# A change to a kernel

A Trainium2 kernel in Tile for eight cores. Each change is traced through the code before it is run; then its result is given, and at the end why.

## The inputs

From the reference program:

~~~python
kernel_name = 'mk_seq_postln_d1_jaxref_r2_29f903'
_drawn_inputs = setup_float32
def setup_float32(seed: int=0):
    np.random.seed(seed)
    _w = jnp.asarray
    def _L0_attn_setup():
        import jax, jax.numpy as jnp
        import numpy as np
        B, S, D = (8, 2048, 512)
        H, DK, DV, L = (8, 64, 64, 128)
        key = jax.random.key(0)
        ks = jax.random.split(key, 6)
        x = jax.random.normal(ks[0], (B, S, D), dtype=jnp.float32)
        sd = 1.0 / np.sqrt(D)
        Wq = jax.random.normal(ks[1], (D, H * DK), dtype=jnp.float32) * sd
        Wk = jax.random.normal(ks[2], (D, H * DK), dtype=jnp.float32) * sd
        Wv = jax.random.normal(ks[3], (D, H * DV), dtype=jnp.float32) * sd
        betas = jax.random.normal(ks[4], (1, H, 1, DV), dtype=jnp.float32)
        Wo = jax.random.normal(ks[5], (H * DV, D), dtype=jnp.float32) * (1.0 / np.sqrt(H * DV))
        return {'x': x, 'Wq': Wq, 'Wk': Wk, 'Wv': Wv, 'betas': betas, 'Wo': Wo}
    _L0_attn_in = _L0_attn_setup()
    def _L0_ffn_setup():
        import jax, jax.numpy as jnp
        import numpy as np
        EPS = 1e-05
        def _quantize(W):
            gamma = jnp.mean(jnp.abs(W))
            return jnp.clip(jnp.round(W / (gamma + EPS)), -1.0, 1.0)
        key = jax.random.key(0)
        k_x, k_w1, k_b1, k_w2, k_b2 = jax.random.split(key, 5)
        n_embd = 512
        d_ff = 4 * n_embd
        B, S = (4, 2048)
        bound1 = 1.0 / np.sqrt(n_embd)
        bound2 = 1.0 / np.sqrt(d_ff)
        x = jax.random.normal(k_x, (B, S, n_embd), dtype=jnp.float32)
        W1 = jax.random.uniform(k_w1, (d_ff, n_embd), jnp.float32, -bound1, bound1)
        b1 = jax.random.uniform(k_b1, (d_ff,), jnp.float32, -bound1, bound1)
        W2 = jax.random.uniform(k_w2, (n_embd, d_ff), jnp.float32, -bound2, bound2)
        b2 = jax.random.uniform(k_b2, (n_embd,), jnp.float32, -bound2, bound2)
        return {'x': x, 'W1': W1, 'b1': b1, 'W2': W2, 'b2': b2}
    _L0_ffn_in = _L0_ffn_setup()
    _d = {'L0_attn_x': _L0_attn_in['x'], 'L0_attn_Wq': _L0_attn_in['Wq'], 'L0_attn_Wk': _L0_attn_in['Wk'], 'L0_attn_Wv': _L0_attn_in['Wv'], 'L0_attn_betas': _L0_attn_in['betas'], 'L0_attn_Wo': _L0_attn_in['Wo'], 'L0_ffn_W1': _L0_ffn_in['W1'], 'L0_ffn_b1': _L0_ffn_in['b1'], 'L0_ffn_W2': _L0_ffn_in['W2'], 'L0_ffn_b2': _L0_ffn_in['b2']}
    _x0 = _d['L0_attn_x']
    _d['L0_attn_x'] = jax.random.normal(jax.random.fold_in(jax.random.key(0), 1), (8, 1024, 512), dtype=_x0.dtype)
    del _x0
    return _d
def setup_float32(seed=0):
    import zlib
    import numpy as np
    out = dict(_drawn_inputs(seed))
    spreads = {}
    factors = {'L0_ffn_b1': 43.484, 'L0_ffn_b2': 64.0}
    for name, (base, spread) in spreads.items():
        noise = np.random.default_rng([zlib.crc32(name.encode()), seed]).standard_normal(out[name].shape)
        drawn = base * np.exp(spread * noise) if base else spread * noise
        out[name] = jnp.asarray(drawn.astype(out[name].dtype))
    for name, factor in factors.items():
        out[name] = (out[name] * factor).astype(out[name].dtype)
    return out
def setup_inputs():
    return {k: jnp.asarray(v).astype(jnp.bfloat16) for k, v in setup_float32(0).items()}
~~~

## The kernel

This version passes the check below.

~~~python
from concourse import bass, mybir
from concourse.masks import make_identity
from concourse.libnrt import PhysicalAddress, logical_to_physical_core_id
from concourse.replica_groups import get_dma_mask_from_physical
BF = mybir.dt.bfloat16
F32 = mybir.dt.float32
ALU = mybir.AluOpType
ACT = mybir.ActivationFunctionType
AX = mybir.AxisListType
ENG = mybir.EngineType
GROUPS = [list(range(8))]
MESH = ("core_a", "core_b", "hbm")
EPS = 1e-5
def input_shard_spec():
    return {
        "L0_attn_x": (MESH, None, None),
        "L0_ffn_W1": (MESH, None),
        "L0_ffn_W2": (None, MESH),
    }
def kernel(tc, ins, outs):
    nc = tc.nc
    x, out = ins["L0_attn_x"], outs[0]
    W1, W2 = ins["L0_ffn_W1"], ins["L0_ffn_W2"]
    b1, b2, betas = ins["L0_ffn_b1"], ins["L0_ffn_b2"], ins["L0_attn_betas"]
    NCH, D, NH = 8, 512, 8
    from contextlib import ExitStack
    with ExitStack() as es:
        const = es.enter_context(tc.sbuf_pool(name="const", bufs=1))
        work = es.enter_context(tc.sbuf_pool(name="work", bufs=2))
        stat = es.enter_context(tc.sbuf_pool(name="stat", bufs=4))
        dram = es.enter_context(tc.tile_pool(name="dram", bufs=1, space=bass.MemoryType.DRAM))
        ps = es.enter_context(tc.psum_pool(name="ps", bufs=1))
        def mm_ps():
            return ps.tile([128, 512], F32, name="mm", bufs=7)
        def tr_ps():
            t = ps.tile([128, 8, 128], BF, name="mm", bufs=7)
            return t
        xn = const.tile([128, NCH, D], BF, name="xn")
        xr = x.rearrange("o (c p) d -> p (o c) d", p=128)
        w1s = const.tile([128, 2, 512], BF, name="w1s")
        w2s = const.tile([128, 4, 256], BF, name="w2s")
        wq = const.tile([128, 4, 512], BF, name="wq")
        wk = const.tile([128, 4, 512], BF, name="wk")
        wv = const.tile([128, 4, 512], BF, name="wv")
        wo = const.tile([128, 4, 512], BF, name="wo")
        for i in range(2):
            if i == 0:
                nc.sync.dma_start(out=xn[:, 0, :], in_=xr[:, 0, :])
                nc.scalar.dma_start(out=xn[:, 1, :], in_=xr[:, 1, :])
            else:
                nc.sync.dma_start(out=xn[:, 2:4, :], in_=xr[:, 2:4, :])
            sl = slice(i * 256, i * 256 + 256)
            nc.sync.dma_start(out=wk[:, :, sl], in_=ins["L0_attn_Wk"].rearrange("(k p) n -> p k n", p=128)[:, :, sl])
        for w, nm in ((wq, "Wq"),):
            for i in range(2):
                sl = slice(i * 256, i * 256 + 256)
                nc.sync.dma_start(out=w[:, :, sl], in_=ins["L0_attn_" + nm].rearrange("(k p) n -> p k n", p=128)[:, :, sl])
        g2 = const.tile([2, 256], BF, name="g2")
        nc.scalar.dma_start(out=g2[:].rearrange("q (j d) -> q j d", j=4), in_=betas.rearrange("o (j q) l d -> (o l q) j d", q=2))
        b1n = const.tile([16, 128], BF, name="b1n")
        b2b = const.tile([128, 512], BF, name="b2b")
        nc.sync.dma_start(out=wv[:], in_=ins["L0_attn_Wv"].rearrange("(k p) n -> p k n", p=128))
        nc.sync.dma_start(out=xn[:, 4:8, :], in_=xr[:, 4:8, :])
        nc.sync.dma_start(out=w1s[:], in_=W1.rearrange("(t p) d -> p t d", p=128))
        nc.sync.dma_start(out=w2s[:], in_=W2.rearrange("(t p) f -> p t f", p=128))
        nc.sync.dma_start(out=wo[:], in_=ins["L0_attn_Wo"].rearrange("(k p) n -> p k n", p=128))
        nc.sync.dma_start(out=b1n[:], in_=b1.rearrange("(t p) -> t p", p=128))
        nc.sync.dma_start(out=b2b[:], in_=b2.rearrange("(o d) -> o d", o=1).to_broadcast([128, 512]))
        nc.scalar.preload_act_table_set("natural_log_exp_and_others")
        wz = const.tile([128, 512], BF, name="wz")
        nc.vector.memset(wz[:], 0.0)
        ident = const.tile([128, 128], BF, name="ident")
        make_identity(nc, ident[:])
        ones = const.tile([128, 128], F32, name="ones")
        nc.vector.memset(ones[:], 1.0)
        sel = const.tile([128, 4, 128], BF, name="sel")
        def selectors():
            for q in range(2):
                r = slice(q * 64, q * 64 + 64)
                nc.vector.tensor_copy(out=sel[r], in_=ident[r, q * 64:q * 64 + 4].unsqueeze(2).to_broadcast([64, 4, 128]))
            nc.vector.tensor_copy(out=sel2[:], in_=ident[0:2, 0:2].unsqueeze(2).to_broadcast([2, 2, 64]))
            nc.vector.tensor_copy(out=self2[:], in_=ident[0:2, 0:2].unsqueeze(2).to_broadcast([2, 2, 128]))
        mneg = [const.tile([128, 128], BF, name=f"mneg{i}") for i in range(2)]
        vb = [const.tile([128, 8, 65], BF, name=f"vb{i}") for i in range(3)]
        v2b = [const.tile([128, 8, 65], BF, name=f"v2b{i}") for i in range(3)]
        for t in mneg:
            nc.gpsimd.memset(t[:], 0.0)
        for t in vb + v2b:
            nc.gpsimd.memset(t[:, :, 64:65], 1.0)
        z0l = const.tile([1, 128], BF, name="z0l")
        nc.vector.memset(z0l[:], 1.0)
        z0r = const.tile([1, 4, 65], BF, name="z0r")
        nc.vector.memset(z0r[:], 0.0)
        nc.vector.memset(z0r[:, :, 64:65], 1.0 / 64)
        joinm = {g: const.tile([128, 128], F32, name=f"joinm{g}") for g in (2, 4)}
        gmask = {g: const.tile([128, g], F32, name=f"gmask{g}") for g in (2, 4)}
        epst = const.tile([128, 1], F32, name="epst")
        nc.vector.memset(epst[:], EPS)
        for g, t in gmask.items():
            n = 128 // g
            nc.gpsimd.memset(t[:], 0.0)
            for i in range(g):
                nc.gpsimd.memset(t[i * n:i * n + n, i:i + 1], 1.0)
        def joins():
            for g, t in joinm.items():
                n = 128 // g
                s = stat.tile([128, n], F32, name=f"joins{g}", bufs=1)
                nc.vector.tensor_reduce(out=s[:], in_=ident[:].rearrange("p (b m) -> p m b", b=g), axis=AX.X, op=ALU.add)
                nc.vector.tensor_copy(out=t[:].rearrange("p (b m) -> p b m", b=g), in_=s[:].unsqueeze(1).to_broadcast([128, g, n]))
        gd = const.tile([128, 8, 64], BF, name="gd")
        gm = const.tile([128, 4, 65], F32, name="gm")
        nc.gpsimd.memset(gm[:], 1.0)
        sel2 = const.tile([2, 2, 64], BF, name="sel2")
        self2 = const.tile([2, 2, 128], BF, name="self2")
        gsg = const.tile([2, 2, 256], BF, name="gsg")
        ge = const.tile([2, 256], F32, name="ge")
        gq = const.tile([2, 2, 256], F32, name="gq")
        def gate_a():
            nc.vector.scalar_tensor_tensor(out=ge[:], in0=g2[:], scalar=-1.0, in1=g2[:], op0=ALU.mult, op1=ALU.min)
            nc.scalar.activation(ge[:], ge[:], ACT.Exp)
            nc.scalar.activation(ge[:], ge[:], ACT.Ln, bias=1.0)
        def gate_b():
            for i, sgn in enumerate((-1.0, 1.0)):
                nc.vector.tensor_scalar(out=gq[:, i], in0=g2[:], scalar1=sgn, scalar2=0.0, op0=ALU.mult, op1=ALU.max)
                nc.vector.tensor_tensor(out=gq[:, i], in0=gq[:, i], in1=ge[:], op=ALU.add)
            nc.scalar.activation(gsg[:], gq[:], ACT.Exp, scale=-1.0)
        def gates():
            p = mm_ps()
            for q in range(2):
                nc.tensor.matmul(p[:].rearrange("p (j q d) -> p j q d", q=2, d=64)[:, :, q, :], lhsT=self2[:, q, :], rhs=gsg[:, 1, :], start=q == 0, stop=q == 1, skip_group_check=True)
            nc.scalar.copy(out=gd[:].rearrange("p h d -> p (h d)"), in_=p[:])
            p = mm_ps()
            nc.tensor.matmul(p[:, 0:256], lhsT=sel2[:].rearrange("k a b -> k (a b)"), rhs=gsg[:, 0, :], start=True, stop=True)
            nc.scalar.copy(out=gm[:, :, 0:64], in_=p[:, 0:256].rearrange("p (a b) -> p a b", a=4))
        asum = const.tile([128, 2], F32, name="asum")
        asall = const.tile([128, 8, 2], F32, name="asall")
        wraw = const.tile([128, 2, 8, 128], BF, name="wraw")
        wqt = const.tile([128, 2, 1024], BF, name="wqt")
        wall = [const.tile([128, 8, 1024], BF, name=f"wall{i}") for i in range(2)]
        w1t = wall[0][:].rearrange("p r (c f) -> p r c f", c=4)
        w2t = wall[1][:].rearrange("p r (t d) -> p (r t) d", t=2)
        b1c = const.tile([128, 16], F32, name="b1c")
        def wprep_sum1():
            nc.vector.tensor_reduce(out=asum[:, 0:1], in_=w1s[:], axis=AX.XY, op=ALU.add, apply_absolute_value=True)
        def wprep_sum2():
            nc.vector.tensor_reduce(out=asum[:, 1:2], in_=w2s[:], axis=AX.XY, op=ALU.add, apply_absolute_value=True)
        def wprep_gather():
            with tc.collective(replica_groups=GROUPS, shared_outs=[asall[:]], sems=1) as cc:
                inc = cc.remote_dma_broadcast_einops(asall[:], asum[:], remote_sem=cc.sems[0], repeat="R p f -> S p R f")
                cc.wait_inc(cc.sems[0], inc, acquire=[asall[:]])
        def wprep_xpose(m, g):
            tp = tr_ps()
            for j in range(4):
                k = g * 4 + j
                if m == 0:
                    dc, ft = k // 2, k % 2
                    src = w1s[:, ft, dc * 128:(dc + 1) * 128]
                else:
                    ft, dc = k // 4, k % 4
                    src = w2s[:, dc, ft * 128:(ft + 1) * 128]
                nc.tensor.transpose(tp[:, j, :], src, ident[:])
            (nc.vector.tensor_copy if g else nc.scalar.copy)(out=wraw[:, m, g * 4:g * 4 + 4, :], in_=tp[:, 0:4, :])
        thr = const.tile([128, 2, 2], F32, name="thr")
        s2 = const.tile([128, 2], F32, name="s2")
        def wprep_s2():
            nc.vector.tensor_reduce(out=s2[:], in_=asall[:].rearrange("p r k -> p k r"), axis=AX.X, op=ALU.add)
        def wprep_thr():
            gps = mm_ps()
            nc.tensor.matmul(gps[:, 0:2], lhsT=ones[:], rhs=s2[:], start=True, stop=True)
            nc.vector.tensor_scalar(out=thr[:, 0, :], in0=gps[:, 0:2], scalar1=0.5 / (2048 * 512), scalar2=0.5 * EPS, op0=ALU.mult, op1=ALU.add)
            nc.vector.tensor_scalar(out=thr[:, 1, :], in0=thr[:, 0, :], scalar1=-1.0, scalar2=None, op0=ALU.mult)
            b1p = tr_ps()
            nc.tensor.transpose(b1p[:, 0, 0:16], b1n[:], ident[0:16, 0:16])
            nc.vector.tensor_copy(out=b1c[:], in_=b1p[:, 0, 0:16])
        def wprep_quant(m):
            src = wraw[:, m].rearrange("p a b -> p (a b)")
            nc.vector.tensor_scalar(out=wqt[:, m, :], in0=src, scalar1=thr[:, 0, m:m + 1], scalar2=None, op0=ALU.is_gt)
            tb = work.tile([128, 1024], BF, name="tb", bufs=1)
            nc.vector.tensor_scalar(out=tb[:], in0=src, scalar1=thr[:, 1, m:m + 1], scalar2=None, op0=ALU.is_lt)
            pool_op(nc.gpsimd.tensor_tensor, out=wqt[:, m, :], in0=wqt[:, m, :], in1=tb[:], op=ALU.subtract)
            with tc.collective(replica_groups=GROUPS, shared_outs=[wall[m][:]], sems=1) as cc:
                inc = cc.remote_dma_broadcast_einops(wall[m][:], wqt[:, m, :], remote_sem=cc.sems[0], repeat="R p f -> S p R f")
                cc.wait_inc(cc.sems[0], inc, acquire=[wall[m][:]])
        xT = const.tile([128, 4, 1024], BF, name="xT")
        qT = [const.tile([128, 4, 512], BF, name=f"qT{i}") for i in range(2)]
        kT = [const.tile([128, 4, 512], BF, name=f"kT{i}") for i in range(2)]
        y = xn
        yT = xT
        memp = ps.tile([128, 4, 65], F32, name="memp")
        class LN:
            def __init__(self, pre, dst, on_act):
                self.pre, self.dst, self.on_act = pre, dst, on_act
                st = stat.tile([128, 6], F32, name="bst")
                nc.vector.bn_stats(out=st[:], in_=pre)
                self.mv = stat.tile([128, 2], F32, name="bmv")
                nc.vector.bn_aggr(out=self.mv[:], in_=st[:])
            def rstd(self):
                self.rs = stat.tile([128, 1], F32, name="brs")
                nc.scalar.activation(self.rs[:], self.mv[:, 1:2], ACT.Ln, bias=epst[:])
                nc.scalar.activation(self.rs[:], self.rs[:], ACT.Exp, scale=-0.5)
            def apply(self):
                mv, rs = self.mv, self.rs
                if self.on_act:
                    nm = stat.tile([128, 1], F32, name="bnm")
                    nc.vector.tensor_scalar(out=nm[:], in0=mv[:, 0:1], scalar1=rs[:, 0:1], scalar2=-1.0, op0=ALU.mult, op1=ALU.mult)
                    nc.scalar.activation(self.dst, self.pre, ACT.Identity, bias=nm[:], scale=rs[:])
                else:
                    nc.vector.tensor_scalar(out=self.dst, in0=self.pre, scalar1=mv[:, 0:1], scalar2=rs[:, 0:1], op0=ALU.subtract, op1=ALU.mult)
        def xpose(c):
            evac = nc.vector.tensor_copy if c in (1, 3) else nc.scalar.copy
            tp = tr_ps()
            for k in range(4):
                nc.tensor.transpose(tp[:, k, :], xn[:, c, k * 128:(k + 1) * 128], ident[:])
            evac(out=xT[:, :, c * 128:(c + 1) * 128], in_=tp[:, 0:4, :])
        def project(half, which, pr, part=None):
            n = 512 if part is None else 256
            o = 0 if part is None else part * 256
            hs = slice(half * 512 + o, half * 512 + o + n)
            w, dst = (wk, kT[half]) if which else (wq, qT[half])
            p = mm_ps()
            for k in range(4):
                nc.tensor.matmul(p[:, 0:n], lhsT=w[:, k, pr * 128:(pr + 1) * 128], rhs=xT[:, k, hs], start=k == 0, stop=k == 3)
            if (which, pr, part) == (0, 3, None):
                nc.scalar.copy(out=dst[:, pr, 0:128], in_=p[:, 0:128])
                nc.scalar.copy(out=dst[:, pr, 128:n], in_=p[:, 128:n])
            else:
                nc.scalar.copy(out=dst[:, pr, o:o + n], in_=p[:, 0:n])
        pool_last = [None]
        def pool_op(fn, **kw):
            if pool_last[0] is None:
                pool_last[0] = fn(**kw)
            else:
                with tc.issue_after(pool_last[0].ins):
                    pool_last[0] = fn(**kw)
        def elu_a(k, which):
            src = (kT if which else qT)[k.c // 4][:, :, k.cs]
            e = work.tile([128, 4, 128], BF, name="elu", bufs=4)
            nc.vector.tensor_scalar(out=e[:], in0=src, scalar1=0.0, scalar2=None, op0=ALU.min)
            pos = None
            if k.c > 0:
                pos = work.tile([128, 4, 128], BF, name="pos", bufs=4)
                nc.vector.tensor_scalar(out=pos[:], in0=src, scalar1=0.0, scalar2=None, op0=ALU.max)
            k.elu[which] = src, e, pos
        def elu_b(k, which):
            e = k.elu[which][1]
            nc.scalar.activation(e[:], e[:], ACT.Exp)
        def elu_c(k, which):
            src, e, pos = k.elu[which]
            d = work.tile([128, 4, 128], BF, name="skT" if which else "sqT")
            if pos is None:
                nc.vector.scalar_tensor_tensor(out=d[:], in0=src, scalar=1.0, in1=e[:], op0=ALU.add, op1=ALU.max)
            else:
                pool_op(nc.gpsimd.tensor_tensor, out=d[:], in0=pos[:], in1=e[:], op=ALU.add)
            k.s[which] = d
        mem_prev = [None]
        class Chunk:
            pass
        def at_scores(k):
            c, half, cs = k.c, k.c // 4, k.cs
            k.mn = mneg[c % 2]
            S = [mm_ps() for q in range(2)]
            for pr in range(4):
                for q in range(2):
                    r = slice(q * 64, q * 64 + 64)
                    nc.tensor.matmul(S[q][:, pr * 128:pr * 128 + 128], lhsT=qT[half][r, pr, cs], rhs=kT[half][r, pr, cs], start=True, stop=True)
            for q in range(2):
                nc.vector.tensor_reduce(out=k.mn[:, q * 64:q * 64 + 4], in_=S[q][:].rearrange("p (a b) -> p a b", a=4), axis=AX.X, op=ALU.max, negate=True)
        def at_values(k):
            c = k.c
            p = mm_ps()
            for j in range(4):
                nc.tensor.matmul(p[:], lhsT=xT[:, j, c * 128:c * 128 + 128], rhs=wv[:, j, :], start=j == 0, stop=j == 3)
            k.v, k.v2 = vb[c % 3], v2b[c % 3]
            nc.scalar.copy(out=k.v[:, :, 0:64], in_=p[:].rearrange("p (h d) -> p h d", h=8))
            pool_op(nc.gpsimd.tensor_tensor, out=k.v2[:, :, 0:64], in0=k.v[:, :, 0:64], in1=gd[:], op=ALU.mult)
        def at_maxt(k):
            tp = tr_ps()
            nc.tensor.transpose(tp[:, 0, :], k.mn[:], ident[:])
            k.mT = work.tile([128, 128], BF, name="mT")
            nc.vector.tensor_copy(out=k.mT[:], in_=tp[:, 0, :])
        def at_skt(k):
            if k.c == NCH - 1:
                return
            tp = tr_ps()
            for pr in range(4):
                nc.tensor.transpose(tp[:, pr, :], k.s[1][:, pr, :], ident[:])
            k.sk = work.tile([128, 512], BF, name="sk")
            nc.vector.tensor_copy(out=k.sk[:], in_=tp[:, 0:4, :].rearrange("p a b -> p (a b)"))
        def at_probs(k):
            half, cs = k.c // 4, k.cs
            ST = [mm_ps() for q in range(2)]
            for pr in range(4):
                for q in range(2):
                    r = slice(q * 64, q * 64 + 64)
                    nc.tensor.matmul(ST[q][:, pr * 128:pr * 128 + 128], lhsT=kT[half][r, pr, cs], rhs=qT[half][r, pr, cs], start=pr == 0, stop=False, skip_group_check=True)
            for pr in range(4):
                for q in range(2):
                    r = slice(q * 64, q * 64 + 64)
                    nc.tensor.matmul(ST[q][:, pr * 128:pr * 128 + 128], lhsT=sel[r, pr, :], rhs=k.mT[r, :], start=False, stop=True, skip_group_check=True)
            k.PT = work.tile([128, 2, 512], BF, name="PT")
            for q in range(2):
                nc.scalar.activation(k.PT[:, q, :], ST[q][:], ACT.Exp, scale=0.125)
        def normed(dst, ps2, stname):
            for q in range(2):
                a3 = ps2[q][:, 0:260].rearrange("p (a b) -> p a b", b=65)
                ra = stat.tile([128, 4], F32, name=stname)
                nc.vector.reciprocal(out=ra[:], in_=a3[:, :, 64])
                nc.vector.tensor_tensor(out=dst[:, :, q, :], in0=a3[:, :, 0:64], in1=ra[:].unsqueeze(2).to_broadcast([128, 4, 64]), op=ALU.mult)
        def at_read(k):
            if k.c == 0:
                return
            mem = mem_prev[0]
            k.tA = work.tile([128, 4, 2, 64], BF, name="tA")
            A = [mm_ps() for q in range(2)]
            for pr in range(4):
                for q in range(2):
                    r = slice(q * 64, q * 64 + 64)
                    nc.tensor.matmul(A[q][:, pr * 65:pr * 65 + 65], lhsT=k.s[0][r, pr, :], rhs=mem[r, pr, :], start=True, stop=True)
            normed(k.tA, A, "ra")
        def at_write(k):
            if k.c == NCH - 1:
                return
            if k.c == 0:
                nc.tensor.matmul(memp[:].rearrange("p a b -> p (a b)"), lhsT=z0l[:], rhs=z0r[:].rearrange("p a b -> p (a b)"), start=True, stop=False, skip_group_check=True)
            for pr in range(4):
                for q in range(2):
                    h = 2 * pr + q
                    nc.tensor.matmul(memp[q * 64:q * 64 + 64, pr, :], lhsT=k.sk[:, h * 64:h * 64 + 64], rhs=k.v[:, h, :], start=False, stop=False, skip_group_check=True)
            mem = work.tile([128, 4, 65], BF, name="mem")
            nc.vector.tensor_tensor(out=mem[:], in0=memp[:], in1=gm[:], op=ALU.mult)
            mem_prev[0] = mem
        def at_local(k):
            B = [mm_ps() for q in range(2)]
            tB = work.tile([128, 4, 2, 64], BF, name="tB")
            for q in range(2):
                for pr in range(4):
                    nc.tensor.matmul(B[q][:, pr * 65:pr * 65 + 65], lhsT=k.PT[:, q, pr * 128:pr * 128 + 128], rhs=k.v2[:, 2 * pr + q, :], start=True, stop=True)
            normed(tB, B, "rb")
            k.att = k.tB = tB
        def at_sum(k):
            if k.c > 0:
                k.att = work.tile([128, 4, 2, 64], BF, name="att")
                if k.c < 6:
                    pool_op(nc.gpsimd.tensor_tensor, out=k.att[:], in0=k.tA[:], in1=k.tB[:], op=ALU.add)
                else:
                    nc.vector.tensor_tensor(out=k.att[:], in0=k.tA[:], in1=k.tB[:], op=ALU.add)
        def at_attt(k):
            tp = tr_ps()
            for pr in range(4):
                nc.tensor.transpose(tp[:, pr, :], k.att[:, pr].rearrange("p q d -> p (q d)"), ident[:])
            k.aT = work.tile([128, 4, 128], BF, name="aT")
            nc.scalar.copy(out=k.aT[:], in_=tp[:, 0:4, :])
        def at_out(k):
            p = mm_ps()
            on_pe = k.c in (1, 2)
            if on_pe:
                nc.tensor.matmul(p[:], lhsT=ident[:], rhs=xn[:, k.c, :], start=True, stop=False)
            for pr in range(4):
                nc.tensor.matmul(p[:], lhsT=k.aT[:, pr, :], rhs=wo[:, pr, :], start=not on_pe and pr == 0, stop=pr == 3)
            if not on_pe:
                r = work.tile([128, 512], F32, name="res")
                nc.vector.tensor_tensor(out=r[:], in0=p[:], in1=xn[:, k.c, :], op=ALU.add)
                p = r
            k.ln = LN(p[:], y[:, k.c, :], True)
        def at_rstd(k):
            k.ln.rstd()
        def at_norm(k):
            k.ln.apply()
        def at_yt(k):
            tp = tr_ps()
            for j in range(4):
                nc.tensor.transpose(tp[:, j, :], y[:, k.c, j * 128:(j + 1) * 128], ident[:])
            nc.scalar.copy(out=yT[:, :, k.c * 128:k.c * 128 + 128], in_=tp[:, 0:4, :])
        FG = [(0, 2), (2, 4), (4, 6), (6, 7), (7, 8)]
        hts, hps = {}, {}
        def ffn1(g, ft):
            c0, c1 = FG[g]
            n = (c1 - c0) * 128
            if ft == 0:
                hts[g] = work.tile([128, 16, 256], BF, name="hT")
            hT = hts[g]
            if n == 256:
                p = mm_ps()[:, 0:256]
            else:
                if ft % 4 == 0:
                    hps[g] = mm_ps()
                p = hps[g][:, ft % 4 * 128:ft % 4 * 128 + 128]
            for j in range(4):
                nc.tensor.matmul(p, lhsT=w1t[:, ft // 2, j, (ft % 2) * 128:(ft % 2) * 128 + 128], rhs=yT[:, j, c0 * 128:c1 * 128], start=j == 0, stop=j == 3, skip_group_check=n < 256)
            if n == 256:
                ffn1_act(hT, ft, n, p, ft % 2 == 0 or g < 2)
            elif ft % 4 == 3:
                for i in range(4):
                    ffn1_act(hT, ft - 3 + i, n, hps[g][:, i * 128:i * 128 + 128], ft != 7)
        def ffn1_act(hT, ft, n, p, on_act):
            if on_act:
                nc.scalar.activation(hT[:, ft, 0:n], p, ACT.Relu, bias=b1c[:, ft:ft + 1])
            else:
                nc.vector.tensor_scalar(out=hT[:, ft, 0:n], in0=p, scalar1=b1c[:, ft:ft + 1], scalar2=0.0, op0=ALU.add, op1=ALU.max)
        f2 = {}
        def ffn2_res(c):
            yb = work.tile([128, 512], BF, name="yb")
            pool_op(nc.gpsimd.tensor_tensor, out=yb[:], in0=y[:, c, :], in1=b2b[:], op=ALU.add)
            return yb
        def ffn2(c, part):
            g = [i for i, (a, b) in enumerate(FG) if a <= c < b][0]
            cs = slice((c - FG[g][0]) * 128, (c - FG[g][0]) * 128 + 128)
            hT = hts[g]
            if part == 0:
                f2[c, 1] = ffn2_res(c)
                f2[c] = mm_ps()
            p = f2[c]
            for ft in range(part * 4, part * 4 + 4):
                nc.tensor.matmul(p[:], lhsT=hT[:, ft, cs], rhs=w2t[:, ft, :], start=ft == 0, stop=ft == 15)
            if part < 3:
                return
            r = work.tile([128, 512], F32, name="res")
            nc.vector.tensor_tensor(out=r[:], in0=p[:], in1=f2[c, 1][:], op=ALU.add)
            o = work.tile([128, 512], BF, name="o", bufs=3)
            f2[c, 2] = o
            f2[c, 3] = LN(r[:], o[:], False)
        fl = Chunk()
        fl.s, fl.o = {}, {}
        UNITS = [(0, 64), (64, 32), (96, 32)]
        def ffn2_last(u, part):
            c = NCH - 1
            t0, n = UNITS[u]
            G, W = 128 // n, 4 * n
            t0 += (c - FG[-1][0]) * 128
            hT = hts[len(FG) - 1]
            if part == 0:
                if u == 0:
                    fl.yb = ffn2_res(c)
                fl.p = mm_ps()
                for g in range(G):
                    nc.tensor.matmul(fl.p[g * n:g * n + n, 0:W], lhsT=ident[:, UNITS[u][0]:UNITS[u][0] + n], rhs=fl.yb[:, g * W:g * W + W], start=True, stop=False, skip_group_check=True)
            p = fl.p
            for ft in range(part * 4, part * 4 + 4):
                for g in range(G):
                    nc.tensor.matmul(p[g * n:g * n + n, 0:W], lhsT=hT[:, ft, t0:t0 + n], rhs=w2t[:, ft, g * W:g * W + W], start=False, stop=ft == 15, skip_group_check=True)
            if part < 3:
                return
            st = stat.tile([128, 6], F32, name="bst")
            nc.vector.bn_stats(out=st[:], in_=p[:, 0:W])
            sm = stat.tile([128, 4, 6], F32, name="bsm")
            nc.vector.tensor_tensor(out=sm[:, 0:G, :], in0=st[:].unsqueeze(1).to_broadcast([128, G, 6]), in1=gmask[G][:].unsqueeze(2).to_broadcast([128, G, 6]), op=ALU.mult)
            fl.s[u] = p, sm
        def ffn2_last_join(u):
            G = 128 // UNITS[u][1]
            p, sm = fl.s[u]
            pm = mm_ps()
            for i in range(4):
                r = slice(i * 32, i * 32 + 32)
                nc.tensor.matmul(pm[r, 0:6 * G], lhsT=joinm[G][:, r], rhs=sm[:, 0:G, :].rearrange("p g s -> p (g s)"), start=True, stop=True)
            mv = stat.tile([128, 2], F32, name="bmv")
            nc.vector.bn_aggr(out=mv[:], in_=pm[:, 0:6 * G])
            rs = stat.tile([128, 1], F32, name="brs")
            nc.scalar.activation(rs[:], mv[:, 1:2], ACT.Ln, bias=epst[:])
            nc.scalar.activation(rs[:], rs[:], ACT.Exp, scale=-0.5)
            fl.s[u] = p, mv, rs
        def ffn2_last_norm(u):
            p, mv, rs = fl.s[u]
            n = UNITS[u][1]
            W = 4 * n
            o = work.tile([128, W], BF, name=f"oh{n}")[:]
            if u < 2:
                nm = stat.tile([128, 1], F32, name="bnm")
                nc.vector.tensor_scalar(out=nm[:], in0=mv[:, 0:1], scalar1=rs[:, 0:1], scalar2=-1.0, op0=ALU.mult, op1=ALU.mult)
                nc.scalar.activation(o, p[:, 0:W], ACT.Identity, bias=nm[:], scale=rs[:])
            else:
                nc.vector.tensor_scalar(out=o, in0=p[:, 0:W], scalar1=mv[:, 0:1], scalar2=rs[:, 0:1], op0=ALU.subtract, op1=ALU.mult)
            fl.o[u] = o
            if u == 2:
                send_last()
        def ffn_rstd(c):
            f2[c, 3].rstd()
        def ffn_norm(c):
            f2[c, 3].apply()
            send(c, f2[c, 2])
        recv = dram.tile([6, 7, 128, 512], BF, name="recv")
        recvs = const.tile([128, 7, 512], BF, name="recvs")
        recvh = const.tile([64, 7, 512], BF, name="recvh")
        recvq = dram.tile([2, 7, 32, 512], BF, name="recvq")
        outr = out.rearrange("b (c p) d -> c b p d", p=128)
        occ = [None]
        def send(c, o):
            cc = occ[0]
            for arm in tc.SwitchCoreId([ENG.Pool, ENG.SP], n=128):
                rank = arm.logical % 8
                root = logical_to_physical_core_id(arm.logical - rank, arm.node_id_4, trn_type="TRN2")
                if rank == 0:
                    nc.sync.dma_start(out=outr[c, 0], in_=o[:])
                    dst = recv[c] if c < 6 else recvs[:]
                    cc.wait_entry_barrier(synchronizes=[dst])
                    total = 0
                    for s in range(1, 8):
                        sp = logical_to_physical_core_id(arm.logical + s, arm.node_id_4, trn_type="TRN2")
                        total += bin(get_dma_mask_from_physical(sp, root)).count("1")
                    cc.wait_inc(cc.sems[c], total, acquire=[dst])
                    nc.sync.dma_start(out=outr[c, 1:8] if c < 6 else outr[c, 1:8].rearrange("b p d -> p b d"), in_=dst)
                else:
                    pa = PhysicalAddress.from_phys(root, node_id=arm.node_id_4)
                    cc.remote_dma(recv[c, rank - 1] if c < 6 else recvs[:, rank - 1, :], o[:], remote_sem=cc.sems[c], pid=pa.pnc, routing_id=pa.rid,
                                  dma_engine_mask=get_dma_mask_from_physical(arm.pa.phys, root))
        def send_last():
            cc, c = occ[0], NCH - 1
            for arm in tc.SwitchCoreId([ENG.Pool, ENG.SP, ENG.Activation], n=128):
                rank = arm.logical % 8
                root = logical_to_physical_core_id(arm.logical - rank, arm.node_id_4, trn_type="TRN2")
                if rank == 0:
                    total = 0
                    for s in range(1, 8):
                        sp = logical_to_physical_core_id(arm.logical + s, arm.node_id_4, trn_type="TRN2")
                        total += bin(get_dma_mask_from_physical(sp, root)).count("1")
                    queue = [nc.sync, nc.sync, nc.scalar]
                    rows = [outr[c][:, t0:t0 + n, :] for t0, n in UNITS]
                    for u, (_, n) in enumerate(UNITS):
                        queue[u].dma_start(out=rows[u][0].rearrange("t (g d) -> g t d", g=128 // n), in_=fl.o[u])
                    cc.wait_entry_barrier(synchronizes=[recvh[:], recvq[:]])
                    for u, (_, n) in enumerate(UNITS):
                        dst = recvq[u - 1] if u else recvh[:]
                        cc.wait_inc(cc.sems[c + u], total if u else total * 2, acquire=[dst])
                        queue[u].dma_start(out=rows[u][1:8] if u else rows[u][1:8].rearrange("b t d -> t b d"), in_=dst)
                else:
                    pa = PhysicalAddress.from_phys(root, node_id=arm.node_id_4)
                    for u, (_, n) in enumerate(UNITS):
                        if u:
                            parts = [(recvq[u - 1, rank - 1].rearrange("t (g d) -> g t d", g=4), fl.o[u])]
                        else:
                            parts = [(recvh[:, rank - 1, g * 256:g * 256 + 256], fl.o[u][g * n:g * n + n, :]) for g in range(2)]
                        for d, s in parts:
                            cc.remote_dma(d, s, remote_sem=cc.sems[c + u], pid=pa.pnc, routing_id=pa.rid,
                                          dma_engine_mask=get_dma_mask_from_physical(arm.pa.phys, root))
        ev = []
        chunks = [Chunk() for c in range(NCH)]
        for c, k in enumerate(chunks):
            k.c, k.cs, k.elu, k.s = c, slice((c % 4) * 128, (c % 4) * 128 + 128), {}, {}
        def at(t, fn, *a):
            ev.append((t, len(ev), fn, a))
        for c in range(NCH):
            k = chunks[c]
            if c > 0:
                for w, t in ((1, -3.2), (0, 0.3)):
                    if w == 1 and c == NCH - 1:
                        continue
                    for i, f in enumerate((elu_a, elu_b, elu_c)):
                        at(4 * c + t + (0, 0.5, 0.9)[i], f, k, w)
            for dt, fn in ((0 if c == 0 else -1.05, at_scores), (-0.7 if c == 4 else 0.2, at_values), (1.9, at_skt), (1.15, at_maxt), (3, at_probs), (3.1, at_read), (3.2, at_write),
                           (5.2, at_local), (5.45, at_sum), (8, at_attt), (9.3, at_out), (10 if c < 4 else 9.75, at_rstd), (11.05 if c == 1 else 10.4 if c < 4 else 10.2, at_norm), (12.05 if c == 1 else 12.2, at_yt)):
                at(4 * c + dt, fn, k)
        at(0.03, wprep_gather)
        at(0.25, xpose, 5)
        at(1.1, xpose, 6)
        at(2.5, xpose, 7)
        for i in range(4):
            at(1 if i == 0 else 3.6 + i, wprep_xpose, i // 2, i % 2)
        at(6.5, wprep_s2)
        at(36, joins)
        at(6.85, wprep_thr)
        at(7.6, wprep_quant, 0)
        at(11.5, wprep_quant, 1)
        for i in range(8):
            at(5.3 + 1.2 * i, project, 1, 1 - i // 4, i % 4)
        for g, t in enumerate((17.35, 25.2, 33.2, 41.2, 45.2)):
            c0, c1 = FG[g]
            for ft in range(16):
                at(t, ffn1, g, ft)
                t += 0.125 * (c1 - c0)
            for c in range(c0, c1):
                if c == NCH - 1:
                    for u, (_, n) in enumerate(UNITS):
                        for p in range(4):
                            if p == 3 and u > 0:
                                at(t, ffn2_last_join, u - 1)
                            at(t, ffn2_last, u, p)
                            t += n / 256
                        if u > 0:
                            at(t, ffn2_last_norm, u - 1)
                    at(t, ffn2_last_join, u)
                    at(t, ffn2_last_norm, u)
                    continue
                for p in range(4):
                    at(t, ffn2, c, p)
                    t += 0.5
                late = 0.5 if c >= 5 else 0
                at(t - 0.2 + late, ffn_rstd, c)
                at(t + 0.1 + late, ffn_norm, c)
        ev.sort(key=lambda e: e[:2])
        with tc.manual_schedule(engines={ENG.PE, ENG.Activation, ENG.DVE}):
            warm = mm_ps()
            for i in range(4):
                nc.tensor.matmul(warm[:], lhsT=wz[:, 0:128], rhs=wz[:], start=True, stop=True)
            xpose(0)
            xpose(1)
            nc.tensor.matmul(warm[:], lhsT=wz[:, 0:128], rhs=wz[:], start=True, stop=True)
            project(0, 1, 0, 0)
            project(0, 1, 1, 0)
            xpose(2)
            xpose(3)
            project(0, 1, 2, 0)
            project(0, 1, 3, 0)
            gate_a()
            gate_b()
            selectors()
            for pr in range(4):
                project(0, 1, pr, 1)
            elu_a(chunks[0], 1)
            elu_b(chunks[0], 1)
            project(0, 0, 0)
            elu_c(chunks[0], 1)
            project(0, 0, 1)
            gates()
            wprep_sum1()
            project(0, 0, 2)
            wprep_sum2()
            project(0, 0, 3)
            xpose(4)
            for e in [e for e in ev if e[0] < 16]:
                e[2](*e[3])
            with tc.collective(replica_groups=GROUPS, shared_outs=[recv[:], recvs[:], recvh[:], recvq[:]], sems=10) as cc:
                occ[0] = cc
                for e in [e for e in ev if e[0] >= 16]:
                    e[2](*e[3])
~~~

## The check

Each version is built for the chip and then run in the instruction-level simulator with its race detector on. The run must end, and the outputs must be finite and agree with the reference within bounds. A version can fail by a data race, a semaphore race, a deadlock, NaN or inf, wrong values, a read of memory that it has not written, or a refusal by the build. The simulator fills memory that was never written with NaN and refuses most reads of bytes that still belong to an earlier tile. Tile gives a tile its slot at its first write; tiles of one tag take their slots in the order in which the code first writes them, while other ready work may be reordered; a deadlock over slots is found when the kernel is built.

## Change 1, to the kernel above

~~~diff
--- before.py
+++ after.py
@@ -92,8 +92,8 @@
         z0r = const.tile([1, 4, 65], BF, name="z0r")
         nc.vector.memset(z0r[:], 0.0)
         nc.vector.memset(z0r[:, :, 64:65], 1.0 / 64)
-        joinm = {g: const.tile([128, 128], F32, name=f"joinm{g}") for g in (2, 4)}
-        gmask = {g: const.tile([128, g], F32, name=f"gmask{g}") for g in (2, 4)}
+        joinm = {g: const.tile([128, 128], F32, name=f"joinm{g}") for g in (4,)}
+        gmask = {g: const.tile([128, g], F32, name=f"gmask{g}") for g in (4,)}
         epst = const.tile([128, 1], F32, name="epst")
         nc.vector.memset(epst[:], EPS)
         for g, t in gmask.items():
@@ -421,7 +421,7 @@
             f2[c, 3] = LN(r[:], o[:], False)
         fl = Chunk()
         fl.s, fl.o = {}, {}
-        UNITS = [(0, 64), (64, 32), (96, 32)]
+        UNITS = [(32 * i, 32) for i in range(4)]
         def ffn2_last(u, part):
             c = NCH - 1
             t0, n = UNITS[u]
@@ -462,15 +462,15 @@
             p, mv, rs = fl.s[u]
             n = UNITS[u][1]
             W = 4 * n
-            o = work.tile([128, W], BF, name=f"oh{n}")[:]
-            if u < 2:
+            o = work.tile([128, W], BF, name=f"oh{n}", bufs=4)[:]
+            if u < 3:
                 nm = stat.tile([128, 1], F32, name="bnm")
                 nc.vector.tensor_scalar(out=nm[:], in0=mv[:, 0:1], scalar1=rs[:, 0:1], scalar2=-1.0, op0=ALU.mult, op1=ALU.mult)
                 nc.scalar.activation(o, p[:, 0:W], ACT.Identity, bias=nm[:], scale=rs[:])
             else:
                 nc.vector.tensor_scalar(out=o, in0=p[:, 0:W], scalar1=mv[:, 0:1], scalar2=rs[:, 0:1], op0=ALU.subtract, op1=ALU.mult)
             fl.o[u] = o
-            if u == 2:
+            if u == 3:
                 send_last()
         def ffn_rstd(c):
             f2[c, 3].rstd()
@@ -479,8 +479,7 @@
             send(c, f2[c, 2])
         recv = dram.tile([6, 7, 128, 512], BF, name="recv")
         recvs = const.tile([128, 7, 512], BF, name="recvs")
-        recvh = const.tile([64, 7, 512], BF, name="recvh")
-        recvq = dram.tile([2, 7, 32, 512], BF, name="recvq")
+        recvq = dram.tile([4, 7, 32, 512], BF, name="recvq")
         outr = out.rearrange("b (c p) d -> c b p d", p=128)
         occ = [None]
         def send(c, o):
@@ -512,25 +511,24 @@
                     for s in range(1, 8):
                         sp = logical_to_physical_core_id(arm.logical + s, arm.node_id_4, trn_type="TRN2")
                         total += bin(get_dma_mask_from_physical(sp, root)).count("1")
-                    queue = [nc.sync, nc.sync, nc.scalar]
                     rows = [outr[c][:, t0:t0 + n, :] for t0, n in UNITS]
-                    for u, (_, n) in enumerate(UNITS):
-                        queue[u].dma_start(out=rows[u][0].rearrange("t (g d) -> g t d", g=128 // n), in_=fl.o[u])
-                    cc.wait_entry_barrier(synchronizes=[recvh[:], recvq[:]])
-                    for u, (_, n) in enumerate(UNITS):
-                        dst = recvq[u - 1] if u else recvh[:]
-                        cc.wait_inc(cc.sems[c + u], total if u else total * 2, acquire=[dst])
-                        queue[u].dma_start(out=rows[u][1:8] if u else rows[u][1:8].rearrange("b t d -> t b d"), in_=dst)
+                    def own(u):
+                        nc.gpsimd.dma_start(out=rows[u][0].rearrange("t (g d) -> g t d", g=4), in_=fl.o[u])
+                    own(0)
+                    own(1)
+                    cc.wait_entry_barrier(synchronizes=[recvq[:]])
+                    for u in range(4):
+                        if u == 1:
+                            own(2)
+                        elif u == 2:
+                            own(3)
+                        cc.wait_inc(cc.sems[c + u], total, acquire=[recvq[u]])
+                        (nc.scalar if u % 2 else nc.sync).dma_start(out=rows[u][1:8], in_=recvq[u])
                 else:
                     pa = PhysicalAddress.from_phys(root, node_id=arm.node_id_4)
-                    for u, (_, n) in enumerate(UNITS):
-                        if u:
-                            parts = [(recvq[u - 1, rank - 1].rearrange("t (g d) -> g t d", g=4), fl.o[u])]
-                        else:
-                            parts = [(recvh[:, rank - 1, g * 256:g * 256 + 256], fl.o[u][g * n:g * n + n, :]) for g in range(2)]
-                        for d, s in parts:
-                            cc.remote_dma(d, s, remote_sem=cc.sems[c + u], pid=pa.pnc, routing_id=pa.rid,
-                                          dma_engine_mask=get_dma_mask_from_physical(arm.pa.phys, root))
+                    for u in range(4):
+                        cc.remote_dma(recvq[u, rank - 1].rearrange("t (g d) -> g t d", g=4), fl.o[u], remote_sem=cc.sems[c + u], pid=pa.pnc, routing_id=pa.rid,
+                                      dma_engine_mask=get_dma_mask_from_physical(arm.pa.phys, root))
         ev = []
         chunks = [Chunk() for c in range(NCH)]
         for c, k in enumerate(chunks):
@@ -617,7 +615,7 @@
             xpose(4)
             for e in [e for e in ev if e[0] < 16]:
                 e[2](*e[3])
-            with tc.collective(replica_groups=GROUPS, shared_outs=[recv[:], recvs[:], recvh[:], recvq[:]], sems=10) as cc:
+            with tc.collective(replica_groups=GROUPS, shared_outs=[recv[:], recvs[:], recvq[:]], sems=11) as cc:
                 occ[0] = cc
                 for e in [e for e in ev if e[0] >= 16]:
                     e[2](*e[3])
~~~

### Trace

1. Hunks in order.
 - `joinm`, `gmask` lose key 2 and keep 4.
 - `UNITS` becomes (0,32), (32,32), (64,32), (96,32).
 - `ffn2_last_norm`: tag `oh32` gets bufs=4. The ACT branch takes u<3, DVE takes u=3, and `send_last` fires at u==3.
 - `recvh` (SBUF) goes; `recvq` becomes DRAM [4,7,32,512].
 - `send_last` root arm: own rows leave by `nc.gpsimd.dma_start` through `own(u)`, the barrier covers `recvq` alone, and four waits on sems 7..10 are each followed by a sync or scalar DMA.
 - Sender arm: one `remote_dma` per unit.
 - The collective drops `recvh[:]` and takes sems=11.

2. Do any users of key 2 remain? `G = 128 // n` is 4 for every unit, in `ffn2_last`, in `ffn2_last_join` (`128 // UNITS[u][1]`) and in `gmask[G]`. `joins()` iterates `joinm.items()`, so it fills joinm[4] with n=32: s is [128,32], copied to [128,4,32]. It runs at event 36, ahead of the first join near 48. The gmask loop sets rows 0:32, 32:64, 64:96 and 96:128 of columns 0..3, all legal starts. The names `recvh` and `queue` have no remaining use.

3. Event times. The g=4 ffn1 trips start at 45.2 and end at 47.2. Each unit adds 4 × 32/256 = 0.5, so u=0 runs 47.2–47.7, u=1 to 48.2, u=2 to 48.7, u=3 to 49.2. The total was 1 + 0.5 + 0.5 = 2.0 before and is 2.0 now. At p==3 of u=1, join(0) is queued first, then part 3 of u=1, then norm(0). The same happens for u=2 and u=3. After the loop, `u` is 3, so join(3) and norm(3) follow. Every `fl.s[u]` is set by part 3 as (p, sm), read by join, replaced by (p, mv, rs), then read by norm. No tuple is read in the wrong form.

4. Matmul operands, u=0 and u=3. At u=0, p[g*32:g*32+32, 0:128] for g=0..3 takes lhsT `ident[:, 0:32]` and rhs `fl.yb[:, g*128:g*128+128]`, then `hT[:, ft, 0:32]` with `w2t[:, ft, g*128:...]`. At u=3 the columns are 96:128. `t0 += (c - FG[-1][0]) * 128` adds zero, as FG[-1] is (7,8). hT's written columns are 0:128, so the reads stay inside. Four open accumulation groups share one bank: could one `start=True` clear another? Each g writes its own 32-partition quadrant. The Trainium skill's PSUM page makes the zero region bank × quadrants written and says groups in different quadrants are independent. All W=128 columns are started before any accumulate, so nothing stale is added.

5. PSUM slots: tag `mm` has 7 slots. First writes run p0, p1, pm0, p2, pm1, p3, pm2, pm3: eight tiles after the hps ones. The tight moment is the eighth, pm3, if it takes p0's slot. p0's last reader is ACT norm(0), written before u=2 begins and dependent only on join(0), so PE does not wait on anything behind itself. In the other direction, p1's first write needs one of the hps slots, whose readers (`ffn1_act`) precede it in ACT and DVE order. No slot cycle arises.

6. Small SBUF tags. `bst`, `bsm`, `bmv` and `brs` have 4 slots and four units; earlier LN tiles were consumed in order by then. `bnm` gets u=0..2. `fl.yb` is written at u=0 only and read by part 0 of all four units; no later `yb` is allocated after chunk 7. Could `oh32` deadlock, with its readers placed only in `send_last`? Four tiles are written before that call, and bufs=4 gives four slots: the fourth needs no release. With bufs=2 it would have; `bufs=4` closes it. Space falls: `recvh` (7168 B), joinm2 and joins2 go, and oh32/oh64 go from 1536 B to 1024 B.

7. Statistics. bn_stats on 128 columns of each row gives 6 values. sm masks them by group and joinm[4] sums rows congruent modulo 32, giving pm [128,24]. bn_aggr then merges four groups of equal count. For u=0 this replaces two groups of 256; the mean and variance over 512 columns are the same quantity. pm's four r quadrants are all written before bn_aggr reads them.

8. Norm engines. u=0..2 on ACT: the output SBUF tile is [128,128] BF, its input PSUM, and bias and scale are [128,1] F32. u=3 on DVE has one PSUM tensor input and SBUF scalars. Legal. ACT reading p2 while PE writes p3 concerns distinct banks, and Tile orders same-bank pairs.

9. Shapes of the transfers. rows[u] is outr[7][:, t0:t0+32, :], [8,32,512]; `rows[u][0]` rearranged with g=4 is [4,32,128], against `fl.o[u]` [128,128], whose row g*32+t is group g, token t. The order matches. The sender's `recvq[u, rank-1]` is [32,512] with the same rearrangement, so tokens land as t × 512. The final copy moves [7,32,512] from `recvq[u]` to `rows[u][1:8]`, with slot rank-1 going to batch row rank. Element counts agree: 16384 and 114688.

10. Semaphores. Chunks 0..6 use sems[0..6]; the last uses 7+u = 7, 8, 9, 10, and `sems=11` covers index 10. Each of seven senders issues one `remote_dma` per unit with mask(arm, root), and root waits for `total`, the sum of those bit counts. The old factor 2 belonged to the two parts of u=0; now there is one part, so plain `total` matches. Each sem has one wait and one set of senders, so no different increment can meet it.

11. Root ordering. Do own(2) and own(3), sitting between waits, make a cycle? own(2) needs only ACT norm(2); own(3) needs only DVE norm(3). Neither depends on remote data, and senders need nothing from root after entry. Wait u=0 needs every sender's o[0], produced locally. Waits therefore only delay. Which queue carries `wait_inc` is not in the printed lines, but no placement gives a cycle from these edges.

12. Data order at root. The DMA of `recvq[u]` follows `wait_inc(..., acquire=[recvq[u]])`, which names the same bytes. Reads on sync (u=0, 2) and scalar (u=1, 3) touch disjoint u. Own rows write batch 0, the copies batches 1..7, so no DRAM overlap. `wait_entry_barrier(synchronizes=[recvq[:]])` precedes all four acquires, and `shared_outs` lists `recvq[:]`.

13. The new Pool DMAs. Pool, SP and Activation are all listed in `SwitchCoreId`, so gpsimd is allowed in the arm. The copy moves SBUF to DRAM with no transpose flag; the skill's DMA page permits plain copies on SWDGE. Each moves 128 runs of 256 B, a small descriptor count. Tile supplies the wait on `fl.o[u]`, a tile written by ACT or DVE. After the last unit nothing rewrites `oh32`.

14. Weighing. No fault was followed to an end. The riskiest new access is root's read of `recvq[0]`, formerly in SBUF, with its single-count wait; `cc.wait_inc(cc.sems[c + u], total, acquire=[recvq[u]])` closes it, since each sender now issues one DMA on that semaphore. The residue is the builder's unseen handling of Pool DMAs interleaved with collective waits. The forecast is a pass.

Verdict before the run: it passes the check (chance of passing: 86 in 100).

### Result

The version passed the check.

## Why change 1 passed

A near version deadlocked:

~~~text
concourse.bass_interp.DeadlockException: Deadlock detected!
Tile oh32_3774 (needed by I-3777, InstActivation from kernel.py::469) is waiting for a slot of tag 'oh32' (without tag= or offset=, a tile's tag is its name) of pool 'work' (bufs=2); all of that tag's slots are held by oh32_3600, oh32_3687.
If the tiles on a line above must be live at the same time, raise bufs= for their tag or give some of them another tag.
Core 0, ins I-3786, InstActivation from kernel.py::458 deadlocked waiting for instruction I-3777, InstActivation from kernel.py::469 to start in instruction I-3786
[cut]
~~~

From that version to this one:

~~~diff
--- before.py
+++ after.py
@@ -463,5 +463,5 @@
             n = UNITS[u][1]
             W = 4 * n
-            o = work.tile([128, W], BF, name=f"oh{n}")[:]
+            o = work.tile([128, W], BF, name=f"oh{n}", bufs=4)[:]
             if u < 3:
                 nm = stat.tile([128, 1], F32, name="bnm")
~~~

The tightest place is the staging tag for the last chunk. Each unit's `ffn2_last_norm` first writes one `oh32` tile, and those tiles are read only by the DMAs in `send_last()`, which the code reaches after the fourth norm (`if u == 3`). All four tiles must therefore be live together. `bufs=4` on `o = work.tile([128, W], BF, name=f"oh{n}", bufs=4)[:]` gives each its own slot.

The near version differs only in lacking that argument, so the tag took the pool's 2. Its message says so: `oh32_3600` and `oh32_3687` hold all slots, and `oh32_3774`, the third tile, cannot be placed. Its writer I-3777 is the `Identity` activation of u=2. I-3786, by its line the `Ln` of the last join, waits for I-3777 to start, as `tc.manual_schedule` lists Activation and so keeps ACT in written order. The norm of u=3 and the readers in `send_last()` come later still, so no slot is freed.

Before the change `UNITS` gave one `oh64` tile and two `oh32` tiles, which two slots per tag hold.

The rule comes from the message and the stated slot behaviour: tiles that must be live together need as many slots.

The receive side holds too: each sender makes one `remote_dma` per unit, matching `total`.

On a chip. No chip run of this version is shown, and a pass in the simulator leaves that open.

The trace in hindsight. The forecast was right. Step 6 decided it: four `oh32` tiles before any reader, and "With bufs=2 it would have", which the near run confirms.

Step 11 is false in "Waits therefore only delay": `cc.wait_inc` by default executes nothing and holds no engine; later accesses to `recvq[u]` wait, and `own(2)` and `own(3)`, which make none, are held by no count. The same step left the queue question to unseen lines; that fact answers it. Step 10's "Each sem has one wait" omits the wait for every announced count at the kernel's end; the totals still match.

Step 14 named `recvq[0]` as the riskiest access, while the near fault lay in step 6's tag. The pass settles the doubt about Pool DMAs among the waits for the simulator only.

To carry over. When a split into more units makes more tiles of one tag, and all their readers come after the last unit's write, count the tiles live at that point against the tag's `bufs`.
